# Start-up path of the first lookup table: id spreading through the PE, halved table load and split, padded id load, warm-up split

A Trainium2 kernel in raw Bass, reviewed for correctness before it was run.

## The reference

~~~python
import numpy as np
import jax
import jax.numpy as jnp
def _softmax(x, axis=-1):
    return jax.nn.softmax(x, axis=axis)
def _gelu(x):
    return jax.nn.gelu(x, approximate=True)
def _silu(x):
    return jax.nn.silu(x)
def _sigmoid(x):
    return jax.nn.sigmoid(x)
def _layernorm(x, axis=-1, eps=1e-05):
    m = jnp.mean(x, axis=axis, keepdims=True)
    v = jnp.var(x, axis=axis, keepdims=True)
    return (x - m) / jnp.sqrt(v + eps)
def _scatter_add(tgt, idx, src, axis=0):
    return tgt.at[idx].add(src)
def _segment_sum(src, seg, n):
    return jax.ops.segment_sum(src, seg, n)
kernel_name = 'mk_dlrm_tower_d1_rec_r8_9a555a'
def setup_inputs(seed: int=0):
    np.random.seed(seed)
    _w = jnp.asarray
    def _rec_inputs():
        import jax
        import jax.numpy as jnp
        _tk = jax.random.key(seed)
        ids = jnp.stack([jax.random.randint(jax.random.fold_in(_tk, 200 + f), (512,), 0, v, jnp.int32) for f, v in enumerate([125000, 1000, 12500, 12500, 1250, 1000, 1250, 12500, 1000, 1000, 1000, 1250, 1000, 1000, 1000, 12500, 1000, 12500, 1250, 1000, 1250, 12500, 12500, 1250, 1250, 1000])], axis=1)
        tbl_0 = 0.05 * jax.random.normal(jax.random.fold_in(_tk, 500 + 0), (125000, 128), jnp.float32)
        tbl_1 = 0.05 * jax.random.normal(jax.random.fold_in(_tk, 500 + 1), (1000, 128), jnp.float32)
        tbl_2 = 0.05 * jax.random.normal(jax.random.fold_in(_tk, 500 + 2), (12500, 128), jnp.float32)
        tbl_3 = 0.05 * jax.random.normal(jax.random.fold_in(_tk, 500 + 3), (12500, 128), jnp.float32)
        tbl_4 = 0.05 * jax.random.normal(jax.random.fold_in(_tk, 500 + 4), (1250, 128), jnp.float32)
        tbl_5 = 0.05 * jax.random.normal(jax.random.fold_in(_tk, 500 + 5), (1000, 128), jnp.float32)
        tbl_6 = 0.05 * jax.random.normal(jax.random.fold_in(_tk, 500 + 6), (1250, 128), jnp.float32)
        tbl_7 = 0.05 * jax.random.normal(jax.random.fold_in(_tk, 500 + 7), (12500, 128), jnp.float32)
        tbl_8 = 0.05 * jax.random.normal(jax.random.fold_in(_tk, 500 + 8), (1000, 128), jnp.float32)
        tbl_9 = 0.05 * jax.random.normal(jax.random.fold_in(_tk, 500 + 9), (1000, 128), jnp.float32)
        tbl_10 = 0.05 * jax.random.normal(jax.random.fold_in(_tk, 500 + 10), (1000, 128), jnp.float32)
        tbl_11 = 0.05 * jax.random.normal(jax.random.fold_in(_tk, 500 + 11), (1250, 128), jnp.float32)
        tbl_12 = 0.05 * jax.random.normal(jax.random.fold_in(_tk, 500 + 12), (1000, 128), jnp.float32)
        tbl_13 = 0.05 * jax.random.normal(jax.random.fold_in(_tk, 500 + 13), (1000, 128), jnp.float32)
        tbl_14 = 0.05 * jax.random.normal(jax.random.fold_in(_tk, 500 + 14), (1000, 128), jnp.float32)
        tbl_15 = 0.05 * jax.random.normal(jax.random.fold_in(_tk, 500 + 15), (12500, 128), jnp.float32)
        tbl_16 = 0.05 * jax.random.normal(jax.random.fold_in(_tk, 500 + 16), (1000, 128), jnp.float32)
        tbl_17 = 0.05 * jax.random.normal(jax.random.fold_in(_tk, 500 + 17), (12500, 128), jnp.float32)
        tbl_18 = 0.05 * jax.random.normal(jax.random.fold_in(_tk, 500 + 18), (1250, 128), jnp.float32)
        tbl_19 = 0.05 * jax.random.normal(jax.random.fold_in(_tk, 500 + 19), (1000, 128), jnp.float32)
        tbl_20 = 0.05 * jax.random.normal(jax.random.fold_in(_tk, 500 + 20), (1250, 128), jnp.float32)
        tbl_21 = 0.05 * jax.random.normal(jax.random.fold_in(_tk, 500 + 21), (12500, 128), jnp.float32)
        tbl_22 = 0.05 * jax.random.normal(jax.random.fold_in(_tk, 500 + 22), (12500, 128), jnp.float32)
        tbl_23 = 0.05 * jax.random.normal(jax.random.fold_in(_tk, 500 + 23), (1250, 128), jnp.float32)
        tbl_24 = 0.05 * jax.random.normal(jax.random.fold_in(_tk, 500 + 24), (1250, 128), jnp.float32)
        tbl_25 = 0.05 * jax.random.normal(jax.random.fold_in(_tk, 500 + 25), (1000, 128), jnp.float32)
        _rk = jax.random.fold_in(_tk, 7)
        r_dense_x = -0.000514642 + 1.00011 * jax.random.normal(jax.random.fold_in(_rk, 101), (512, 128), jnp.float32)
        W_top1 = 0.0456912 * jax.random.normal(jax.random.fold_in(_tk, 801), (479, 512), jnp.float32)
        W_top2 = 0.0441942 * jax.random.normal(jax.random.fold_in(_tk, 802), (512, 256), jnp.float32)
        W_top3 = 0.0625 * jax.random.normal(jax.random.fold_in(_tk, 803), (256, 1), jnp.float32)
        b_top1 = jnp.zeros((512,), jnp.float32)
        b_top2 = jnp.zeros((256,), jnp.float32)
        return (r_dense_x, ids, tbl_0, tbl_1, tbl_2, tbl_3, tbl_4, tbl_5, tbl_6, tbl_7, tbl_8, tbl_9, tbl_10, tbl_11, tbl_12, tbl_13, tbl_14, tbl_15, tbl_16, tbl_17, tbl_18, tbl_19, tbl_20, tbl_21, tbl_22, tbl_23, tbl_24, tbl_25, W_top1, b_top1, W_top2, b_top2, W_top3)
    r_dense_x, ids, tbl_0, tbl_1, tbl_2, tbl_3, tbl_4, tbl_5, tbl_6, tbl_7, tbl_8, tbl_9, tbl_10, tbl_11, tbl_12, tbl_13, tbl_14, tbl_15, tbl_16, tbl_17, tbl_18, tbl_19, tbl_20, tbl_21, tbl_22, tbl_23, tbl_24, tbl_25, W_top1, b_top1, W_top2, b_top2, W_top3 = _rec_inputs()
    def _L0_rec_setup():
        import jax, jax.numpy as jnp
        import numpy as np
        F = 26
        D = 128
        B = 2048
        _TRIU_I, _TRIU_J = np.triu_indices(F + 1, k=1)
        _TRIU_I = jnp.asarray(_TRIU_I)
        _TRIU_J = jnp.asarray(_TRIU_J)
        key = jax.random.key(seed)
        k1, k2 = jax.random.split(key)
        sparse_x = jax.random.normal(k1, (B, F, D), dtype=jnp.float32)
        dense_x = jax.random.normal(k2, (B, D), dtype=jnp.float32)
        return {'sparse_x': sparse_x, 'dense_x': dense_x}
    _L0_rec_all = _L0_rec_setup()
    _L0_rec_in = {k: v for k, v in _L0_rec_all.items() if k in ()}
    del _L0_rec_all
    return {'r_dense_x': r_dense_x, 'ids': ids, 'tbl_0': tbl_0, 'tbl_1': tbl_1, 'tbl_2': tbl_2, 'tbl_3': tbl_3, 'tbl_4': tbl_4, 'tbl_5': tbl_5, 'tbl_6': tbl_6, 'tbl_7': tbl_7, 'tbl_8': tbl_8, 'tbl_9': tbl_9, 'tbl_10': tbl_10, 'tbl_11': tbl_11, 'tbl_12': tbl_12, 'tbl_13': tbl_13, 'tbl_14': tbl_14, 'tbl_15': tbl_15, 'tbl_16': tbl_16, 'tbl_17': tbl_17, 'tbl_18': tbl_18, 'tbl_19': tbl_19, 'tbl_20': tbl_20, 'tbl_21': tbl_21, 'tbl_22': tbl_22, 'tbl_23': tbl_23, 'tbl_24': tbl_24, 'tbl_25': tbl_25, 'W_top1': W_top1, 'b_top1': b_top1, 'W_top2': W_top2, 'b_top2': b_top2, 'W_top3': W_top3}
def reference(r_dense_x, ids, tbl_0, tbl_1, tbl_2, tbl_3, tbl_4, tbl_5, tbl_6, tbl_7, tbl_8, tbl_9, tbl_10, tbl_11, tbl_12, tbl_13, tbl_14, tbl_15, tbl_16, tbl_17, tbl_18, tbl_19, tbl_20, tbl_21, tbl_22, tbl_23, tbl_24, tbl_25, W_top1, b_top1, W_top2, b_top2, W_top3):
    import jax
    import jax.numpy as jnp
    def _L0_rec_ref(sparse_x, dense_x):
        import jax, jax.numpy as jnp
        import numpy as np
        F = 26
        D = 128
        B = 2048
        _TRIU_I, _TRIU_J = np.triu_indices(F + 1, k=1)
        _TRIU_I = jnp.asarray(_TRIU_I)
        _TRIU_J = jnp.asarray(_TRIU_J)
        combined = jnp.concatenate([sparse_x, dense_x[:, None, :]], axis=1)
        interact = jnp.einsum('bfd,bgd->bfg', combined, combined)
        return interact[:, _TRIU_I, _TRIU_J]
    e = jnp.stack([tbl_0[ids[:, 0]], tbl_1[ids[:, 1]], tbl_2[ids[:, 2]], tbl_3[ids[:, 3]], tbl_4[ids[:, 4]], tbl_5[ids[:, 5]], tbl_6[ids[:, 6]], tbl_7[ids[:, 7]], tbl_8[ids[:, 8]], tbl_9[ids[:, 9]], tbl_10[ids[:, 10]], tbl_11[ids[:, 11]], tbl_12[ids[:, 12]], tbl_13[ids[:, 13]], tbl_14[ids[:, 14]], tbl_15[ids[:, 15]], tbl_16[ids[:, 16]], tbl_17[ids[:, 17]], tbl_18[ids[:, 18]], tbl_19[ids[:, 19]], tbl_20[ids[:, 20]], tbl_21[ids[:, 21]], tbl_22[ids[:, 22]], tbl_23[ids[:, 23]], tbl_24[ids[:, 24]], tbl_25[ids[:, 25]]], axis=1)
    z = _L0_rec_ref(e, r_dense_x)
    z = z.reshape(z.shape[0], -1)
    h = jnp.concatenate([z, r_dense_x], axis=1)
    h = jnp.maximum(h @ W_top1 + b_top1, 0.0)
    h = jnp.maximum(h @ W_top2 + b_top2, 0.0)
    y = h @ W_top3
    return y
_drawn_inputs = setup_inputs
def setup_inputs(seed=0):
    import zlib
    import numpy as np
    out = dict(_drawn_inputs(seed))
    spreads = {'b_top1': (0.0, 0.1), 'b_top2': (0.0, 0.1)}
    factors = {}
    for name, (base, spread) in spreads.items():
        noise = np.random.default_rng([zlib.crc32(name.encode()), seed]).standard_normal(out[name].shape)
        drawn = base * np.exp(spread * noise) if base else spread * noise
        out[name] = jnp.asarray(drawn.astype(out[name].dtype))
    for name, factor in factors.items():
        out[name] = (out[name] * factor).astype(out[name].dtype)
    return out
~~~

## The kernel before

This version passed the check below.

~~~python
from contextlib import ExitStack
import concourse.bass as bass
from concourse import mybir
P = 128
B = 512
D = 128
NTAB = 26
F = NTAB + 1
DENSE = NTAB
PAIRS = F * (F - 1) // 2
N1, N2 = 512, 256
TILES = B // P
S = 32
SLOTS = P // S
BANK = 512
HALF = S // 2
C1, C2 = N1 // P, N2 // P
LOOKUP = [1, 5, 8, 9, 10, 12, 13, 14, 16, 19, 25]
NL = len(LOOKUP)
FULL = 10
LATER_T = 1
VOC = 1000
VC = 8
VK = VOC // VC
VM = VK // 16 * 16
VD = 3
ACHUNKS = [2, 3, 2, 2, 3] + [2] * (NL - 5)
ABEFORE = [sum(ACHUNKS[:_k]) for _k in range(NL + 1)]
AWAY = 3
RAW = 3
WARM = 12
LOC = VC // 2
ROWB = 3
RUN = 2
GATHER = [f for f in range(NTAB) if f not in LOOKUP] + LOOKUP[FULL:]
NGA = len(GATHER)
ORDER = GATHER + LOOKUP[:FULL] + [DENSE]
SLOT_OF = {f: n for n, f in enumerate(ORDER)}
GROUPS = [[4, 4, 4, 4], [4, 4, 4, 3], [4, 4, 4, 3], [4, 4, 4, 2, 1]]
GROUP_AT = [(_t, _g, sum(GROUPS[_t][:_g]), _m) for _t in range(TILES) for _g, _m in enumerate(GROUPS[_t])]
FIRST = [sum(len(_g) for _g in GROUPS[:_t]) for _t in range(TILES + 1)]
GROUPS_AFTER = {2: [0], 3: [1], 4: [2], 5: [3], 7: [4], 8: [5], 9: [6]}
DENSE_AFTER = 6
def first_tile(k):
    return 0 if k < FULL else LATER_T
FI = F - 1
GSIZE = [3, 3, 3, 3, 3, 3, 4, 4]
GFROM = [sum(GSIZE[:_g]) for _g in range(len(GSIZE))]
GPITCH = [_a + _m for _a, _m in zip(GFROM, GSIZE)]
GAT = [sum(_m * _p for _m, _p in zip(GSIZE[:_g], GPITCH)) for _g in range(len(GSIZE) + 1)]
ZC = 3
ZK = GAT[-1] // ZC
assert ZK * ZC == GAT[-1] and ZK <= P and sum(GSIZE) == FI
AHALF = 5
JPART = [0, GFROM[2], GFROM[AHALF], FI]
def pair_rows():
    row = {(a, b): a * (2 * F - a - 1) // 2 + b - a - 1 for a in range(F) for b in range(a + 1, F)}
    out = [None] * (ZC * P)
    for g, size in enumerate(GSIZE):
        for m in range(size):
            j = GFROM[g] + m + 1
            for i in range(j):
                c, n = divmod(GAT[g] + m * GPITCH[g] + i, ZK)
                out[c * P + n] = row[tuple(sorted((ORDER[i], ORDER[j])))]
    return out
def build(nc, denseT_in, ids, ids_lookup, tables, W1, W2, b1, b2w3_in, y):
    fp32 = mybir.dt.float32
    fp32r = mybir.dt.float32r
    u32 = mybir.dt.uint32
    i32 = mybir.dt.int32
    i16 = mybir.dt.int16
    ALU = mybir.AluOpType
    ACT = mybir.ActivationFunctionType
    with ExitStack() as ctx:
        def sb(name, shape, dt=fp32):
            return ctx.enter_context(nc.sbuf_tensor(name, shape, dt))
        def ps(name, shape):
            return ctx.enter_context(nc.psum_tensor(name, shape, fp32))
        def sem(name):
            return ctx.enter_context(nc.semaphore(name))
        ids_sb = sb("ids_sb", [P, TILES, NTAB], i32)
        ids_bc = sb("ids_bc", [P, NL, B], i16)
        rows = sb("rows", [P, ROWB, NGA, D])
        ident = sb("ident", [P, P])
        ident_r = sb("ident_r", [P, P], fp32r)
        vnr_i = sb("vnr_i", [P, VC], i32)
        vnr = sb("vnr", [P, VC])
        table_raw = sb("table_raw", [VK, RAW, VC, D])
        table_hi = sb("table_hi", [VK, 2, VC, D], fp32r)
        table_lo = sb("table_lo", [VK, 2, VC, D], fp32r)
        onehot = sb("onehot", [VK, 2, VC, B], fp32r)
        away = sb("away", [VK, 2, AWAY, B])
        featT = sb("featT", [P, TILES, P // RUN, F, RUN])
        denseT = sb("denseT", [P, TILES, P])
        gramT = sb("gramT", [P, FI, S])
        z = sb("z", [P, 2, GAT[-1]])
        zT = sb("zT", [P, ZC, 2, P])
        w1 = sb("w1", [P, ZC + 1, N1])
        w2 = sb("w2", [P, C1, N2])
        b1c = sb("b1c", [P, C1])
        b2w3 = sb("b2w3", [P, 2, N2])
        h1T = sb("h1T", [P, 2, C1, P])
        h2b = sb("h2b", [P, N2])
        h2w = sb("h2w", [P, N2])
        y_sb = sb("y_sb", [P, TILES])
        ps_tp = [ps(f"ps_tp{i}", [P, 4, P]) for i in range(2)]
        ps_gram = ps("ps_gram", [P, 2, BANK])
        ps_z = ps("ps_z", [P, BANK // P, P])
        ps_h1 = [ps(f"ps_h1{i}", [P, TILES, P]) for i in range(2)]
        ps_h2_bank = ps("ps_h2", [P, BANK])
        vnr_ps = ps_z[0:VK, BANK // P - 1, 0:VC]
        last_z = [ps_tp[0][:, 0, :], ps_z[:, 1, :], ps_gram[:, 0, 0:P]]
        ps_h2 = [ps_h2_bank[:, 0:N2]] * (TILES - 1) + [ps_tp[1][:, 0:2, :].rearrange("p a b -> p (a b)")]
        table_bank = [ps_gram[:, k % 2, :] for k in range(FULL)] + [ps_h2_bank]
        ids_in = sem("ids_in")
        bc_in = [sem(f"bc_in_{k}") for k in range(NL)]
        dense_in = sem("dense_in")
        dense_used = sem("dense_used")
        w1_in = sem("w1_in")
        w1_dense_in = sem("w1_dense_in")
        w2_in = sem("w2_in")
        small_in = sem("small_in")
        raw_in = [sem(f"raw_in_{i}") for i in range(RAW)]
        ident_zero = sem("ident_zero")
        ident_ready = sem("ident_ready")
        ident_r_ready = sem("ident_r_ready")
        vnr_ready = sem("vnr_ready")
        vnr_copied = sem("vnr_copied")
        rows_in = [[sem(f"rows_in_{t}_{g}") for g in range(len(GROUPS[t]))] for t in range(TILES)]
        hi_done = sem("hi_done")
        lo_done = sem("lo_done")
        onehot_dve = sem("onehot_dve")
        away_done = sem("away_done")
        warm_done = sem("warm_done")
        onehot_act = sem("onehot_act")
        table_done = sem("table_done")
        table_used = sem("table_used")
        group_done = sem("group_done")
        group_used = sem("group_used")
        gram_done = sem("gram_done")
        gramT_done = sem("gramT_done")
        z_done = sem("z_done")
        z_act = sem("z_act")
        ztp_done = sem("ztp_done")
        zT_done = sem("zT_done")
        ztp_last = sem("ztp_last")
        zT_act = sem("zT_act")
        zT_dve = sem("zT_dve")
        h1_done = sem("h1_done")
        h1_relu = sem("h1_relu")
        h2_done = sem("h2_done")
        h2_biased = sem("h2_biased")
        y_ready = sem("y_ready")
        y_out = sem("y_out")
        def square(g):
            return gramT[:, GFROM[g]:GFROM[g] + GSIZE[g], 0:GPITCH[g]]
        def packed(t, g):
            return z[:, t % 2, GAT[g]:GAT[g + 1]].rearrange("p (j i) -> p j i", i=GPITCH[g])
        def ids_of(k):
            return ids_bc[0:VK, k, first_tile(k) * P:B]
        def h1_of(t, n):
            if t < TILES - 1:
                return ps_h1[t % 2][:, n, :]
            return ps_h1[1 - n // (C1 // 2)][:, n % (C1 // 2), :]
        def spread(k):
            return ids_lookup[:, k * B:(k + 1) * B].broadcast_to([P, B])
        block = ctx.enter_context(nc.Block())
        @block.sync
        def _(sp):
            def load_table(k):
                src = tables[LOOKUP[k]].rearrange("(k c) d -> k c d", c=VC)
                if k >= RAW:
                    sp.wait_ge(hi_done, k - RAW + 1)
                    sp.wait_ge(lo_done, 2 * (k - RAW + 1))
                sp.dma_start(table_raw[0:VM, k % RAW], src[0:VM]).then_inc(raw_in[k % RAW], 16)
                sp.dma_start(table_raw[VM:VK, k % RAW], src[VM:VK]).then_inc(raw_in[k % RAW], 16)
            def spread_ids(k):
                sp.dma_start(ids_bc[:, k, :], spread(k)).then_inc(bc_in[k], 16)
            def load_w1(c):
                sp.dma_start(w1[:, c, :], W1[:, c, :]).then_inc(w1_in, 16)
            def load_w2(c):
                sp.dma_start(w2[:, 2 * c:2 * c + 2, :], W2[:, 2 * c:2 * c + 2, :]).then_inc(w2_in, 16)
            sp.dma_start(ids_sb[:, :, :], ids.rearrange("(p t) f -> p t f", t=TILES)).then_inc(ids_in, 16)
            load_table(0)
            spread_ids(1)
            load_table(1)
            spread_ids(2)
            load_table(2)
            spread_ids(3)
            load_table(3)
            spread_ids(4)
            for k in range(RAW + 1, NL):
                load_table(k)
                if k < NL - 1:
                    spread_ids(k + 1)
                if k == RAW + 1:
                    sp.dma_start(denseT[:, :, :], denseT_in.rearrange("d (t p) -> d t p", p=P)).then_inc(dense_in, 16)
                if k == RAW + 2:
                    sp.dma_start(w1[:, ZC, :], W1[:, ZC, :]).then_inc(w1_dense_in, 16)
            for c in range(ZC):
                load_w1(c)
            sp.dma_start(b1c[:, :], b1).then_inc(small_in, 16)
            for c in range(C1 // 2):
                load_w2(c)
            sp.dma_start(b2w3[:, :, :].rearrange("p a n -> p (a n)"), b2w3_in.broadcast_to([P, 2 * N2])).then_inc(small_in, 16)
            sp.wait_ge(y_ready, TILES)
            with nc.allow_non_contiguous_dma(reason="four results of a sample row are 16 bytes"):
                sp.dma_start(y.rearrange("(p t) o -> p (t o)", t=TILES), y_sb[:, :]).then_inc(y_out, 16)
            sp.wait_ge(y_out, 16)
        @block.gpsimd
        def _(pool):
            nc.gpsimd.memset(ident[:, :], 0.0).then_inc(ident_zero, 1)
            nc.gpsimd.iota(vnr_i[:, :], pattern=[[1, VC]], base=0, channel_multiplier=VC).then_inc(vnr_ready, 1)
            pool.wait_ge(ident_zero, 1)
            nc.gpsimd.affine_select(out=ident[:, :], in_=ident[:, :], compare_op=ALU.not_equal, fill=1.0,
                                    base=0, pattern=[[-1, P]], channel_multiplier=1).then_inc(ident_ready, 1)
            pool.wait_ge(ids_in, 16)
            for t in range(TILES):
                if t >= ROWB:
                    pool.wait_ge(group_done, FIRST[t - ROWB + 1])
                for g, count in enumerate(GROUPS[t]):
                    at = sum(GROUPS[t][:g])
                    for n in range(at, at + count):
                        f = GATHER[n]
                        nc.gpsimd.indirect_dma_start(
                            out=rows[:, t % ROWB, n, :], out_offset=None, in_=tables[f],
                            in_offset=bass.IndirectOffsetOnAxis(ap=ids_sb[:, t, f:f + 1].bitcast(u32), axis=0),
                        ).then_inc(rows_in[t][g], 16)
        @block.tensor
        def _(pe):
            def keep_busy(count):
                for _ in range(count):
                    nc.tensor.matmul(ps_h1[0][:, 0:ZC, :], ident_r[:, :],
                                     ident_r[:, :].rearrange("k (o p) -> k o p", o=1).broadcast_to([P, ZC, P]),
                                     start=True, stop=True)
            def lookup(k):
                if 2 <= k < FULL:
                    pe.wait_ge(table_used, k - 1)
                at = first_tile(k) * P
                pe.wait_ge(hi_done, k + 1)
                for n in range(2 * VC):
                    part, c = (n // VC, n % VC) if k == 0 else (n % 2, n // 2)
                    if c in (0, VD) and part == 0:
                        pe.wait_ge(onehot_dve, 2 * k + c // VD + 1)
                    if c == VC - ACHUNKS[k] and part == 0:
                        pe.wait_ge(onehot_act, k + 1)
                    if c in (0, LOC) and part == 1:
                        pe.wait_ge(lo_done, 2 * k + c // LOC + 1)
                    last = nc.tensor.matmul(table_bank[k][:, at:B], (table_hi, table_lo)[part][:, k % 2, c, :],
                                            onehot[:, k % 2, c, at:B], start=n == 0, stop=n == 2 * VC - 1)
                last.then_inc(table_done, 1)
            def transpose_group(n):
                t, g, at, m = GROUP_AT[n]
                if n >= 2:
                    pe.wait_ge(group_used, n - 1)
                pe.wait_ge(rows_in[t][g], 16 * m)
                for k in range(m):
                    last = nc.tensor.transpose(ps_tp[n % 2][:, k, :], rows[:, t % ROWB, at + k, :], ident[:, :])
                last.then_inc(group_done, 1)
            def gram(t, bank):
                if bank == 0:
                    pe.wait_ge(group_used, FIRST[t + 1])
                    pe.wait_ge(table_used, FULL if t < LATER_T else NL)
                    pe.wait_ge(dense_used, 1 if t == 0 else 2)
                    if t >= 1:
                        pe.wait_ge(gramT_done, t)
                for k in range(HALF):
                    for s in range(SLOTS):
                        p = s * S + bank * HALF + k
                        last = nc.tensor.matmul(ps_gram[s * S:s * S + FI, bank, k * FI:(k + 1) * FI], featT[:, t, p // RUN, 0:FI, p % RUN],
                                                featT[:, t, p // RUN, 1:F, p % RUN], start=True, stop=True, tile_position=(0, s * S))
                last.then_inc(gram_done, 1)
            def transpose_z(t):
                pe.wait_ge(z_done, t + 1)
                if t >= 1:
                    pe.wait_ge(zT_done, t)
                for c in range(ZC):
                    last = nc.tensor.transpose(ps_z[0:ZK, c, :], z[:, t % 2, c * ZK:(c + 1) * ZK], ident[:, :])
                last.then_inc(ztp_done, 1)
            def transpose_last_z(c):
                t = TILES - 1
                if c == 0:
                    pe.wait_ge(z_act, AHALF)
                else:
                    pe.wait_ge(z_done, t + c)
                if c == 1:
                    pe.wait_ge(zT_done, t)
                nc.tensor.transpose(last_z[c][0:ZK], z[:, t % 2, c * ZK:(c + 1) * ZK], ident[:, :]).then_inc(ztp_last, 1)
            def layer1_dense(t, columns=range(C1)):
                if t == 0:
                    pe.wait_ge(dense_in, 16)
                    pe.wait_ge(w1_dense_in, 16)
                elif 2 <= t < TILES - 1 or columns[-1] < C1 // 2:
                    pe.wait_ge(h1_relu, C1 * (t - 1))
                elif t == TILES - 1:
                    pe.wait_ge(h1_relu, C1 * t)
                for n in columns:
                    nc.tensor.matmul(h1_of(t, n), w1[:, ZC, n * P:(n + 1) * P], denseT[:, t, :],
                                     start=n == 0 or t == TILES - 1 and n == C1 // 2, stop=False)
            def layer1_pairs(t, c, columns=range(C1)):
                for n in columns:
                    last = nc.tensor.matmul(h1_of(t, n), w1[0:ZK, c, n * P:(n + 1) * P], zT[0:ZK, c, t % 2, :],
                                            start=False, stop=c == ZC - 1 and n == columns[-1])
                if c == ZC - 1:
                    last.then_inc(h1_done, 1)
            def pairs(t):
                if t == 0:
                    pe.wait_ge(w1_in, 16 * ZC)
                pe.wait_ge(zT_done, t + 1)
                for c in range(ZC):
                    layer1_pairs(t, c)
            def layer2(t):
                if t == 0:
                    pe.wait_ge(w2_in, 16 * C1 // 2)
                elif t < TILES - 1:
                    pe.wait_ge(y_ready, t)
                for c in range(C1):
                    pe.wait_ge(h1_relu, C1 * t + c + 1)
                    last = nc.tensor.matmul(ps_h2[t], h1T[:, t % 2, c, :], w2[:, c, :],
                                            start=c == 0 and t < TILES - 1, stop=c == C1 - 1)
                last.then_inc(h2_done, 1)
            def bias_last():
                pe.wait_ge(group_used, FIRST[TILES])
                nc.tensor.matmul(ps_h2[TILES - 1], ident[:, :], b2w3[:, 0, :], start=True, stop=False)
            pe.wait_ge(ident_r_ready, 1)
            keep_busy(WARM)
            pe.wait_ge(ident_ready, 1)
            for k in range(FULL):
                lookup(k)
                for n in GROUPS_AFTER.get(k, []):
                    transpose_group(n)
                if k == DENSE_AFTER:
                    layer1_dense(0)
            gram(0, 0)
            lookup(FULL)
            gram(0, 1)
            transpose_group(FIRST[2] - 1)
            layer1_dense(1)
            transpose_group(FIRST[2])
            transpose_z(0)
            transpose_group(FIRST[2] + 1)
            pairs(0)
            gram(1, 0)
            layer2(0)
            gram(1, 1)
            layer1_dense(2)
            transpose_group(FIRST[2] + 2)
            transpose_z(1)
            transpose_group(FIRST[2] + 3)
            pairs(1)
            gram(2, 0)
            layer2(1)
            gram(2, 1)
            layer1_dense(TILES - 1, range(C1 // 2))
            transpose_group(FIRST[3])
            transpose_group(FIRST[3] + 1)
            transpose_z(2)
            pe.wait_ge(zT_done, TILES - 1)
            for c in range(ZC):
                layer1_pairs(2, c)
                transpose_group(FIRST[3] + 2 + c)
            t = TILES - 1
            gram(t, 0)
            layer2(t - 1)
            gram(t, 1)
            layer1_dense(t, range(C1 // 2, C1))
            bias_last()
            for c in range(ZC):
                transpose_last_z(c)
                if c == 1:
                    pe.wait_ge(zT_act, 1)
                    layer1_pairs(t, 0)
            for c in range(1, ZC):
                pe.wait_ge(zT_dve, c)
                for half in range(2):
                    layer1_pairs(t, c, range(half * C1 // 2, (half + 1) * C1 // 2))
            layer2(t)
        @block.scalar
        def _(act):
            def split_hi(k):
                act.wait_ge(raw_in[k % RAW], 32 * (k // RAW + 1))
                if k >= 2:
                    act.wait_ge(table_done, k - 1)
                nc.scalar.copy(table_hi[:, k % 2], table_raw[:, k % RAW]).then_inc(hi_done, 1)
            def write_away(k):
                act.wait_ge(bc_in[k], 16)
                if k >= 2:
                    act.wait_ge(onehot_act, k - 1)
                at = first_tile(k) * P
                for a in range(ACHUNKS[k]):
                    c = VC - ACHUNKS[k] + a
                    nc.scalar.activation(away[:, k % 2, a, at:B], ids_of(k), ACT.Abs,
                                         scale=-1.0, bias=vnr[0:VK, c:c + 1]).then_inc(away_done, 1)
            def write_onehot(k):
                if k >= 2:
                    act.wait_ge(table_done, k - 1)
                at = first_tile(k) * P
                act.wait_ge(away_done, ABEFORE[k + 1])
                nc.scalar.activation(onehot[:, k % 2, VC - ACHUNKS[k]:VC, at:B], away[:, k % 2, 0:ACHUNKS[k], at:B], ACT.Relu,
                                     scale=-1.0, bias=1.0).then_inc(onehot_act, 1)
            def copy_table(k):
                t = first_tile(k)
                act.wait_ge(table_done, k + 1)
                nc.scalar.copy(featT[:, t:TILES, :, SLOT_OF[LOOKUP[k]], :].rearrange("d t p r -> d (t p) r"),
                               table_bank[k][:, t * P:B].rearrange("d (p r) -> d p r", r=RUN)).then_inc(table_used, 1)
            def copy_dense(tiles):
                act.wait_ge(dense_in, 16)
                nc.scalar.copy(featT[:, tiles, :, SLOT_OF[DENSE], :].rearrange("d t p r -> d (t p) r"),
                               denseT[:, tiles, :].rearrange("d t (p r) -> d (t p) r", r=RUN)).then_inc(dense_used, 1)
            def copy_group(n):
                t, g, at, m = GROUP_AT[n]
                act.wait_ge(group_done, n + 1)
                nc.scalar.copy(featT[:, t, :, at:at + m, :].rearrange("d p f r -> d f p r"),
                               ps_tp[n % 2][:, 0:m, :].rearrange("d f (p r) -> d f p r", r=RUN)).then_inc(group_used, 1)
            def relu1(t):
                if t == 0:
                    act.wait_ge(small_in, 32)
                for n in range(C1):
                    if n == 0:
                        act.wait_ge(h1_done, t + 1)
                    elif n == C1 // 2 and t == TILES - 1:
                        act.wait_ge(h1_done, t + 2)
                    nc.scalar.activation(h1T[:, t % 2, n, :], h1_of(t, n), ACT.Relu,
                                         bias=b1c[:, n:n + 1]).then_inc(h1_relu, 1)
            act.dma_start(ids_bc[:, 0, :], spread(0)).then_inc(bc_in[0], 16)
            act.wait_ge(vnr_copied, 1)
            nc.scalar.activation(away[:, 0, 0, 0:VC], vnr[0:VK, :], ACT.Abs).then_inc(warm_done, 1)
            act.wait_ge(warm_done, 1)
            write_away(0)
            write_onehot(0)
            split_hi(0)
            write_away(1)
            split_hi(1)
            for k in range(1, FULL):
                write_onehot(k)
                if k == FULL - 1:
                    copy_dense(slice(0, 1))
                write_away(k + 1)
                split_hi(k + 1)
                copy_table(k - 1)
                for n in GROUPS_AFTER.get(k - 1, []):
                    copy_group(n)
            write_onehot(FULL)
            copy_table(FULL - 1)
            for n in GROUPS_AFTER[FULL - 1]:
                copy_group(n)
            copy_table(FULL)
            copy_dense(slice(1, TILES))
            for n in range(FIRST[2] - 1, FIRST[2] + 2):
                copy_group(n)
            relu1(0)
            copy_group(FIRST[2] + 2)
            copy_group(FIRST[2] + 3)
            relu1(1)
            for n in range(FIRST[3], FIRST[4]):
                copy_group(n)
            relu1(2)
            t = TILES - 1
            act.wait_ge(ztp_done, t - 1)
            for g in range(AHALF):
                act.wait_ge(gramT_done, t + (1 if g < 2 else 2))
                nc.scalar.copy(packed(t, g), square(g)).then_inc(z_act, 1)
            act.wait_ge(ztp_last, 1)
            act.wait_ge(h1_done, t - 1)
            nc.scalar.copy(zT[0:ZK, 0, t % 2, :], last_z[0][0:ZK]).then_inc(zT_act, 1)
            relu1(t)
        @block.vector
        def _(dve):
            def split_lo(k, c):
                dve.wait_ge(hi_done, k + 1)
                if k >= 2:
                    dve.wait_ge(table_done, k - 1)
                nc.vector.tensor_tensor(table_lo[:, k % 2, c:c + LOC], table_raw[:, k % RAW, c:c + LOC],
                                        table_hi[:, k % 2, c:c + LOC].bitcast(fp32), ALU.subtract).then_inc(lo_done, 1)
            def write_onehot(k, c):
                dve.wait_ge(bc_in[k], 16)
                if k >= 2:
                    dve.wait_ge(table_done, k - 1)
                at = first_tile(k) * P
                end = VD if c == 0 else VC - ACHUNKS[k]
                part = [VK, end - c, B - at]
                nc.vector.tensor_tensor(
                    onehot[:, k % 2, c:end, at:B],
                    ids_of(k).rearrange("k (o b) -> k o b", o=1).broadcast_to(part),
                    vnr_ps[:, c:end].rearrange("k (c o) -> k c o", o=1).broadcast_to(part),
                    ALU.is_equal).then_inc(onehot_dve, 1)
            def table(k):
                write_onehot(k, 0)
                split_lo(k, 0)
                write_onehot(k, VD)
                split_lo(k, LOC)
            def transpose_gram(t, low=0, high=FI):
                dve.wait_ge(gram_done, 2 * (t + 1))
                if t >= 1:
                    dve.wait_ge(z_done, t)
                nc.vector.transpose(gramT[:, low:high, :],
                                    ps_gram[:, :, 0:HALF * FI].rearrange("p b (q j) -> p j b q", j=FI)[:, low:high]
                                    ).then_inc(gramT_done, 1)
            def pack_pairs(t, groups=range(len(GSIZE))):
                dve.wait_ge(gramT_done, t + (3 if t == TILES - 1 else 1))
                if t >= 2:
                    dve.wait_ge(ztp_done, t - 1)
                for g in groups:
                    last = nc.vector.tensor_copy(packed(t, g), square(g))
                last.then_inc(z_done, 1)
            def copy_zT(t):
                dve.wait_ge(ztp_done, t + 1)
                if t >= 2:
                    dve.wait_ge(h1_done, t - 1)
                nc.vector.tensor_copy(zT[0:ZK, :, t % 2, :], ps_z[0:ZK, 0:ZC, :]).then_inc(zT_done, 1)
            def copy_last_zT(c):
                t = TILES - 1
                dve.wait_ge(ztp_last, c + 1)
                dve.wait_ge(h1_done, t - 1)
                nc.vector.tensor_copy(zT[0:ZK, c, t % 2, :], last_z[c][0:ZK]).then_inc(zT_dve, 1)
            def finish(t):
                dve.wait_ge(h2_done, t + 1)
                if t == 0:
                    dve.wait_ge(small_in, 32)
                src = ps_h2[t]
                if t < TILES - 1:
                    if t >= 1:
                        dve.wait_ge(y_ready, t)
                    nc.vector.tensor_tensor(h2b[:, :], ps_h2[t], b2w3[:, 0, :], ALU.add).then_inc(h2_biased, 1)
                    dve.wait_ge(h2_biased, t + 1)
                    src = h2b[:, :]
                nc.vector.scalar_tensor_tensor(h2w[:, :], src, 0.0, b2w3[:, 1, :], op0=ALU.max, op1=ALU.mult,
                                               accum_out=y_sb[:, t:t + 1]).then_inc(y_ready, 1)
            dve.wait_ge(vnr_ready, 1)
            nc.vector.tensor_copy(vnr[:, :], vnr_i[:, :]).then_inc(vnr_copied, 1)
            nc.vector.tensor_copy(vnr_ps, vnr_i[0:VK, :]).then_inc(vnr_copied, 1)
            dve.wait_ge(ident_ready, 1)
            nc.vector.tensor_copy(ident_r[:, :], ident[:, :]).then_inc(ident_r_ready, 1)
            dve.wait_ge(vnr_copied, 2)
            write_onehot(0, 0)
            write_onehot(0, VD)
            split_lo(0, 0)
            split_lo(0, LOC)
            for k in range(1, NL):
                table(k)
            transpose_gram(0)
            pack_pairs(0)
            copy_zT(0)
            finish(0)
            transpose_gram(1)
            pack_pairs(1)
            copy_zT(1)
            finish(1)
            transpose_gram(2)
            pack_pairs(2)
            copy_zT(2)
            finish(2)
            for low, high in zip(JPART, JPART[1:]):
                transpose_gram(TILES - 1, low, high)
            pack_pairs(TILES - 1, range(AHALF, AHALF + 2))
            pack_pairs(TILES - 1, range(AHALF + 2, len(GSIZE)))
            copy_last_zT(1)
            copy_last_zT(2)
            finish(TILES - 1)
_INS = ["denseT", "ids", "ids_lookup"] + [f"tbl_{i}" for i in range(NTAB)] + ["W1", "W2", "b1", "b2w3"]
def kernel(**inputs):
    import numpy as _np
    import concourse.bacc as _bacc
    from concourse import mybir as _mybir
    from concourse.bass_utils import run_bass_kernel_spmd as _run
    a = {name: _np.ascontiguousarray(value) for name, value in inputs.items()}
    a["denseT"] = a["r_dense_x"].reshape(P, TILES, D).transpose(2, 1, 0).reshape(D, B)
    by_feature = a["ids"].reshape(P, TILES, NTAB).transpose(2, 1, 0)[_np.array(LOOKUP)]
    a["ids_lookup"] = _np.ascontiguousarray(by_feature).view(_np.int16).reshape(1, NL * B, 2)[:, :, 0]
    rows = pair_rows()
    w1 = _np.zeros(((ZC + 1) * P, N1), _np.float32)
    kept = _np.array([n for n, r in enumerate(rows) if r is not None])
    w1[kept] = a["W_top1"][_np.array([r for r in rows if r is not None])]
    w1[ZC * P:] = a["W_top1"][PAIRS:]
    a["W1"] = w1.reshape(ZC + 1, P, N1).transpose(1, 0, 2)
    a["W2"] = a["W_top2"].reshape(C1, P, N2).transpose(1, 0, 2)
    a["b1"] = a["b_top1"].reshape(C1, P).T
    a["b2w3"] = _np.concatenate([a["b_top2"], a["W_top3"][:, 0]]).reshape(1, 2 * N2)
    nc = _bacc.Bacc("TRN2", target_bir_lowering=False, num_devices=1)
    arrays, aps = {}, []
    for name in _INS:
        x = _np.ascontiguousarray(a[name])
        arrays[f"in_{name}"] = x
        aps.append(nc.dram_tensor(f"in_{name}", x.shape, _mybir.dt.from_np(x.dtype), kind="ExternalInput").ap())
    y = nc.dram_tensor("out_y", (B, 1), _mybir.dt.float32, kind="ExternalOutput").ap()
    build(nc, aps[0], aps[1], aps[2], aps[3:3 + NTAB], *aps[3 + NTAB:], y)
    r = _run(nc, [arrays], core_ids=[0])
    return r.results[0]["out_y"]
~~~

## The change

The change shortens the time before the first one-hot lookup can run. The ids of the first lookup table are no longer broadcast to 128 partitions by DMA. One 1 KiB row is loaded, cast to fp16, and spread over 125 partitions by two K=1 matmuls with a row of ones, into one PSUM bank for VectorE and another for ScalarE. The first table arrives and is split in two halves so that the first matmuls can begin on the first half, and the id matrix is padded on the host to 32 columns for a plain contiguous load.

~~~diff
--- before.py
+++ after.py
@@ -27,9 +27,10 @@
 ACHUNKS = [2, 3, 2, 2, 3] + [2] * (NL - 5)
 ABEFORE = [sum(ACHUNKS[:_k]) for _k in range(NL + 1)]
 AWAY = 3
 RAW = 3
-WARM = 12
+WARM = [5, 12]
+IDP = 32
 LOC = VC // 2
 ROWB = 3
 RUN = 2
 GATHER = [f for f in range(NTAB) if f not in LOOKUP] + LOOKUP[FULL:]
@@ -77,10 +78,13 @@
         def ps(name, shape):
             return ctx.enter_context(nc.psum_tensor(name, shape, fp32))
         def sem(name):
             return ctx.enter_context(nc.semaphore(name))
-        ids_sb = sb("ids_sb", [P, TILES, NTAB], i32)
-        ids_bc = sb("ids_bc", [P, NL, B], i16)
+        ids_sb = sb("ids_sb", [P, TILES, IDP], i32)
+        ids_row = sb("ids_row", [1, B], i16)
+        ids_row_f = sb("ids_row_f", [1, B], mybir.dt.float16)
+        ones_f = sb("ones_f", [1, P], mybir.dt.float16)
+        ids_bc = sb("ids_bc", [P, NL - 1, B], i16)
         rows = sb("rows", [P, ROWB, NGA, D])
         ident = sb("ident", [P, P])
         ident_r = sb("ident_r", [P, P], fp32r)
         vnr_i = sb("vnr_i", [P, VC], i32)
@@ -108,13 +112,21 @@
         ps_z = ps("ps_z", [P, BANK // P, P])
         ps_h1 = [ps(f"ps_h1{i}", [P, TILES, P]) for i in range(2)]
         ps_h2_bank = ps("ps_h2", [P, BANK])
         vnr_ps = ps_z[0:VK, BANK // P - 1, 0:VC]
+        ids_ps = ps_h2_bank[0:VK, :]
+        ids_ps_act = ps_h1[1][0:VK, :, :].rearrange("k t p -> k (t p)")
         last_z = [ps_tp[0][:, 0, :], ps_z[:, 1, :], ps_gram[:, 0, 0:P]]
         ps_h2 = [ps_h2_bank[:, 0:N2]] * (TILES - 1) + [ps_tp[1][:, 0:2, :].rearrange("p a b -> p (a b)")]
         table_bank = [ps_gram[:, k % 2, :] for k in range(FULL)] + [ps_h2_bank]
         ids_in = sem("ids_in")
-        bc_in = [sem(f"bc_in_{k}") for k in range(NL)]
+        row_in = sem("row_in")
+        row_cast = sem("row_cast")
+        ones_ready = sem("ones_ready")
+        ids_spread = sem("ids_spread")
+        raw_first = sem("raw_first")
+        hi_first = sem("hi_first")
+        bc_in = [sem(f"bc_in_{k}") for k in range(1, NL)]
         dense_in = sem("dense_in")
         dense_used = sem("dense_used")
         w1_in = sem("w1_in")
         w1_dense_in = sem("w1_dense_in")
@@ -156,9 +168,9 @@
             return gramT[:, GFROM[g]:GFROM[g] + GSIZE[g], 0:GPITCH[g]]
         def packed(t, g):
             return z[:, t % 2, GAT[g]:GAT[g + 1]].rearrange("p (j i) -> p j i", i=GPITCH[g])
         def ids_of(k):
-            return ids_bc[0:VK, k, first_tile(k) * P:B]
+            return ids_bc[0:VK, k - 1, first_tile(k) * P:B]
         def h1_of(t, n):
             if t < TILES - 1:
                 return ps_h1[t % 2][:, n, :]
             return ps_h1[1 - n // (C1 // 2)][:, n % (C1 // 2), :]
@@ -168,20 +180,29 @@
         @block.sync
         def _(sp):
             def load_table(k):
                 src = tables[LOOKUP[k]].rearrange("(k c) d -> k c d", c=VC)
+                if k == 0:
+                    h = slice(0, LOC)
+                    sp.dma_start(table_raw[0:VM, 0, h], src[0:VM, h]).then_inc(raw_first, 16)
+                    sp.dma_start(table_raw[VM:VK, 0, h], src[VM:VK, h]).then_inc(raw_first, 16)
+                    h = slice(LOC, VC)
+                    sp.dma_start(table_raw[0:VM, 0, h], src[0:VM, h]).then_inc(raw_in[0], 16)
+                    sp.dma_start(table_raw[VM:VK, 0, h], src[VM:VK, h]).then_inc(raw_in[0], 16)
+                    return
                 if k >= RAW:
                     sp.wait_ge(hi_done, k - RAW + 1)
                     sp.wait_ge(lo_done, 2 * (k - RAW + 1))
                 sp.dma_start(table_raw[0:VM, k % RAW], src[0:VM]).then_inc(raw_in[k % RAW], 16)
                 sp.dma_start(table_raw[VM:VK, k % RAW], src[VM:VK]).then_inc(raw_in[k % RAW], 16)
             def spread_ids(k):
-                sp.dma_start(ids_bc[:, k, :], spread(k)).then_inc(bc_in[k], 16)
+                sp.dma_start(ids_bc[:, k - 1, :], spread(k)).then_inc(bc_in[k - 1], 16)
             def load_w1(c):
                 sp.dma_start(w1[:, c, :], W1[:, c, :]).then_inc(w1_in, 16)
             def load_w2(c):
                 sp.dma_start(w2[:, 2 * c:2 * c + 2, :], W2[:, 2 * c:2 * c + 2, :]).then_inc(w2_in, 16)
-            sp.dma_start(ids_sb[:, :, :], ids.rearrange("(p t) f -> p t f", t=TILES)).then_inc(ids_in, 16)
+            sp.dma_start(ids_sb[:, :, :], ids).then_inc(ids_in, 16)
+            sp.wait_ge(ids_in, 16)
             load_table(0)
             spread_ids(1)
             load_table(1)
             spread_ids(2)
@@ -209,8 +230,9 @@
             sp.wait_ge(y_out, 16)
         @block.gpsimd
         def _(pool):
             nc.gpsimd.memset(ident[:, :], 0.0).then_inc(ident_zero, 1)
+            nc.gpsimd.memset(ones_f[:, :], 1.0).then_inc(ones_ready, 1)
             nc.gpsimd.iota(vnr_i[:, :], pattern=[[1, VC]], base=0, channel_multiplier=VC).then_inc(vnr_ready, 1)
             pool.wait_ge(ident_zero, 1)
             nc.gpsimd.affine_select(out=ident[:, :], in_=ident[:, :], compare_op=ALU.not_equal, fill=1.0,
                                     base=0, pattern=[[-1, P]], channel_multiplier=1).then_inc(ident_ready, 1)
@@ -236,11 +258,13 @@
             def lookup(k):
                 if 2 <= k < FULL:
                     pe.wait_ge(table_used, k - 1)
                 at = first_tile(k) * P
-                pe.wait_ge(hi_done, k + 1)
+                pe.wait_ge(*((hi_first, 1) if k == 0 else (hi_done, k + 1)))
                 for n in range(2 * VC):
                     part, c = (n // VC, n % VC) if k == 0 else (n % 2, n // 2)
+                    if k == 0 and n == LOC:
+                        pe.wait_ge(hi_done, 1)
                     if c in (0, VD) and part == 0:
                         pe.wait_ge(onehot_dve, 2 * k + c // VD + 1)
                     if c == VC - ACHUNKS[k] and part == 0:
                         pe.wait_ge(onehot_act, k + 1)
@@ -322,9 +346,14 @@
             def bias_last():
                 pe.wait_ge(group_used, FIRST[TILES])
                 nc.tensor.matmul(ps_h2[TILES - 1], ident[:, :], b2w3[:, 0, :], start=True, stop=False)
             pe.wait_ge(ident_r_ready, 1)
-            keep_busy(WARM)
+            keep_busy(WARM[0])
+            pe.wait_ge(ones_ready, 1)
+            pe.wait_ge(row_cast, 1)
+            nc.tensor.matmul(ids_ps, ones_f[:, 0:VK], ids_row_f[:, :], start=True, stop=True).then_inc(ids_spread, 1)
+            nc.tensor.matmul(ids_ps_act, ones_f[:, 0:VK], ids_row_f[:, :], start=True, stop=True).then_inc(ids_spread, 1)
+            keep_busy(WARM[1])
             pe.wait_ge(ident_ready, 1)
             for k in range(FULL):
                 lookup(k)
                 for n in GROUPS_AFTER.get(k, []):
@@ -377,20 +406,29 @@
             layer2(t)
         @block.scalar
         def _(act):
             def split_hi(k):
+                if k == 0:
+                    act.wait_ge(raw_first, 32)
+                    nc.scalar.copy(table_hi[:, 0, 0:LOC], table_raw[:, 0, 0:LOC]).then_inc(hi_first, 1)
+                    act.wait_ge(raw_in[0], 32)
+                    nc.scalar.copy(table_hi[:, 0, LOC:VC], table_raw[:, 0, LOC:VC]).then_inc(hi_done, 1)
+                    return
                 act.wait_ge(raw_in[k % RAW], 32 * (k // RAW + 1))
                 if k >= 2:
                     act.wait_ge(table_done, k - 1)
                 nc.scalar.copy(table_hi[:, k % 2], table_raw[:, k % RAW]).then_inc(hi_done, 1)
             def write_away(k):
-                act.wait_ge(bc_in[k], 16)
+                if k == 0:
+                    act.wait_ge(ids_spread, 2)
+                else:
+                    act.wait_ge(bc_in[k - 1], 16)
                 if k >= 2:
                     act.wait_ge(onehot_act, k - 1)
                 at = first_tile(k) * P
                 for a in range(ACHUNKS[k]):
                     c = VC - ACHUNKS[k] + a
-                    nc.scalar.activation(away[:, k % 2, a, at:B], ids_of(k), ACT.Abs,
+                    nc.scalar.activation(away[:, k % 2, a, at:B], ids_ps_act if k == 0 else ids_of(k), ACT.Abs,
                                          scale=-1.0, bias=vnr[0:VK, c:c + 1]).then_inc(away_done, 1)
             def write_onehot(k):
                 if k >= 2:
                     act.wait_ge(table_done, k - 1)
@@ -421,9 +459,9 @@
                     elif n == C1 // 2 and t == TILES - 1:
                         act.wait_ge(h1_done, t + 2)
                     nc.scalar.activation(h1T[:, t % 2, n, :], h1_of(t, n), ACT.Relu,
                                          bias=b1c[:, n:n + 1]).then_inc(h1_relu, 1)
-            act.dma_start(ids_bc[:, 0, :], spread(0)).then_inc(bc_in[0], 16)
+            act.dma_start(ids_row[:, :], ids_lookup[:, 0:B]).then_inc(row_in, 16)
             act.wait_ge(vnr_copied, 1)
             nc.scalar.activation(away[:, 0, 0, 0:VC], vnr[0:VK, :], ACT.Abs).then_inc(warm_done, 1)
             act.wait_ge(warm_done, 1)
             write_away(0)
@@ -466,24 +504,27 @@
             relu1(t)
         @block.vector
         def _(dve):
             def split_lo(k, c):
-                dve.wait_ge(hi_done, k + 1)
+                dve.wait_ge(*((hi_first, 1) if k == 0 and c == 0 else (hi_done, k + 1)))
                 if k >= 2:
                     dve.wait_ge(table_done, k - 1)
                 nc.vector.tensor_tensor(table_lo[:, k % 2, c:c + LOC], table_raw[:, k % RAW, c:c + LOC],
                                         table_hi[:, k % 2, c:c + LOC].bitcast(fp32), ALU.subtract).then_inc(lo_done, 1)
             def write_onehot(k, c):
-                dve.wait_ge(bc_in[k], 16)
+                if k == 0:
+                    dve.wait_ge(ids_spread, 1)
+                else:
+                    dve.wait_ge(bc_in[k - 1], 16)
                 if k >= 2:
                     dve.wait_ge(table_done, k - 1)
                 at = first_tile(k) * P
                 end = VD if c == 0 else VC - ACHUNKS[k]
                 part = [VK, end - c, B - at]
                 nc.vector.tensor_tensor(
                     onehot[:, k % 2, c:end, at:B],
-                    ids_of(k).rearrange("k (o b) -> k o b", o=1).broadcast_to(part),
-                    vnr_ps[:, c:end].rearrange("k (c o) -> k c o", o=1).broadcast_to(part),
+                    (ids_ps if k == 0 else ids_of(k)).rearrange("k (o b) -> k o b", o=1).broadcast_to(part),
+                    (vnr[0:VK] if k == 0 else vnr_ps)[:, c:end].rearrange("k (c o) -> k c o", o=1).broadcast_to(part),
                     ALU.is_equal).then_inc(onehot_dve, 1)
             def table(k):
                 write_onehot(k, 0)
                 split_lo(k, 0)
@@ -530,8 +571,10 @@
             nc.vector.tensor_copy(vnr[:, :], vnr_i[:, :]).then_inc(vnr_copied, 1)
             nc.vector.tensor_copy(vnr_ps, vnr_i[0:VK, :]).then_inc(vnr_copied, 1)
             dve.wait_ge(ident_ready, 1)
             nc.vector.tensor_copy(ident_r[:, :], ident[:, :]).then_inc(ident_r_ready, 1)
+            dve.wait_ge(row_in, 16)
+            nc.vector.tensor_copy(ids_row_f[:, :], ids_row[:, :]).then_inc(row_cast, 1)
             dve.wait_ge(vnr_copied, 2)
             write_onehot(0, 0)
             write_onehot(0, VD)
             split_lo(0, 0)
@@ -564,10 +607,13 @@
     from concourse import mybir as _mybir
     from concourse.bass_utils import run_bass_kernel_spmd as _run
     a = {name: _np.ascontiguousarray(value) for name, value in inputs.items()}
     a["denseT"] = a["r_dense_x"].reshape(P, TILES, D).transpose(2, 1, 0).reshape(D, B)
+    padded = _np.zeros((P, TILES, IDP), a["ids"].dtype)
+    padded[:, :, :NTAB] = a["ids"].reshape(P, TILES, NTAB)
     by_feature = a["ids"].reshape(P, TILES, NTAB).transpose(2, 1, 0)[_np.array(LOOKUP)]
     a["ids_lookup"] = _np.ascontiguousarray(by_feature).view(_np.int16).reshape(1, NL * B, 2)[:, :, 0]
+    a["ids"] = padded
     rows = pair_rows()
     w1 = _np.zeros(((ZC + 1) * P, N1), _np.float32)
     kept = _np.array([n for n, r in enumerate(rows) if r is not None])
     w1[kept] = a["W_top1"][_np.array([r for r in rows if r is not None])]
~~~

## The check

The check is the build for the chip, then a run in the instruction-level simulator with its race detector on. The run must end, and the outputs must be finite and agree with the reference within bounds. The ways it can end:

A. it passes
B. a data race: two accesses to the same memory (SBUF, PSUM or DRAM) that nothing orders, a PSUM bank conflict among them
C. a semaphore race: a wait that different increments can meet, or an increment or clear that is not ordered with a wait and can change what the wait sees
D. deadlock or hang: instructions wait on each other for ever, whether the build finds the cycle, the simulator stops, or the run times out
E. NaN or inf turns up in an output or on the way
F. wrong values: finite, but they differ from the reference by more than the check allows
G. a read of memory that was never written or still holds another tile's data, or an access out of bounds
H. the build refuses the kernel: no space, an operand or instruction that the hardware rules do not allow, or a check of the builder such as low-precision accumulation
I. the chip stops the program with an error

## The review, before the run

**PSUM banks borrowed for the ids (most risk).** The eight banks are all allocated, so the ids live in banks that have later owners.
- `ids_ps` is `ps_h2_bank`. PE writes it, and VectorE reads it after `dve.wait_ge(ids_spread, 1)`. The next writer is `lookup(FULL)`. By then PE has passed `onehot_dve` >= 1 and >= 2 inside `lookup(0)`, so both VectorE reads are finished.
- `ids_ps_act` is `ps_h1[1]`. ScalarE reads it after `ids_spread` >= 2. The next writer is `layer1_dense(1)`, which has no wait of its own, because t=1 matches none of its branches. The order comes from `lookup(0)`: the Abs activations raise `away_done`, ScalarE waits for `ABEFORE[1]` = 2, then raises `onehot_act`, and PE waits for 1 at c = 6. That closes the chain.
- `keep_busy` writes only `ps_h1[0]`, so the warm-up after the spread touches neither bank being read. VectorE and ScalarE read different banks.

**Written-bits.** The spread matmuls set bits in both banks. `layer1_dense(1)` sets start at n = 0 over all 128 partitions, which clears the whole bank, so n = 1..3 overwrite. The old version already relied on this when it reused `ps_h1`. `lookup(FULL)` also starts at n = 0.

**Semaphore counts.**
- `ids_spread` has two increments from PE, in order. Waits for 1 and for 2 match the existing use of `vnr_copied`.
- `raw_first` gets 16+16 and is waited at 32. `raw_in[0]` still gets 32 for table 0, then 64 at k = 3, as `32 * (k // RAW + 1)` expects.
- `hi_done` still rises once per table, for k = 0 after the second half. `lookup(0)` starts on `hi_first` and waits for `hi_done` at n = 4, which is part 0, c = 4, the first chunk of the second half.
- `split_lo(0, 0)` waits for `hi_first`, and `split_lo(0, LOC)` for `hi_done`.
- `bc_in` and `ids_bc` are both indexed k-1, for k = 1..10 at writer and reader. `ids_of(0)` is never evaluated, because the conditional expressions skip it.

**Reuse of `table_raw` slot 0.** `load_table(3)` waits for `hi_done` >= 1 and `lo_done` >= 2. The first-half ScalarE copy precedes the second on the same engine, and it is also ordered through `hi_first`, `split_lo` and `lo_done`.

**Deadlock.** The chain is ScalarE DMA, `row_in`, VectorE cast, `row_cast`, PE spread, then VectorE and ScalarE. VectorE raises `ident_r_ready` before it waits for the row, and PE needs only that, `ones_ready` and `row_cast`. GpSimd waits for none of these. SP's new wait on `ids_in` follows its own DMA. No cycle exists.

**Operands.** The spread matmul has K = 1, M = 125, N = 512, with an fp32 output of exactly one bank. The k = 0 compare takes ids from PSUM and `vnr[0:VK]` from SBUF. The Trainium skill's PSUM page allows one PSUM tensor input per VectorE instruction, and this choice of `vnr` over `vnr_ps` keeps to that. `vnr` is ordered by `vnr_copied` >= 2 on VectorE.

**Uninitialised reads.** The spread writes partitions 0..124, columns 0..511; readers take exactly that. `ones_f` is wholly set. Padded id columns are zero and never indexed.

**Numerics.** Ids are below 1000, exact in fp16, and 1.0 × id with one term is exact in fp32. Equality and Relu(1 − |v − id|) therefore give exact one-hots.

**Host side.** `ids_lookup` is computed before `a["ids"] = padded`, and the (p, t) row order is unchanged.

**Space.** SBUF comes to about 199.8 KB per partition, about 1.4 KB more than the passing version and below the roughly 208 KiB usable.

The place that deserves the least trust is `layer1_dense(1)` overwriting `ps_h1[1]` on a purely transitive order. The builder's acceptance of the fp16 K=1 matmul comes next.

Chances: A 92%, B 3%, C 1%, D 1%, E 0.5%, F 0.5%, G 0.5%, H 1%, I 0.5%.

Forecast: A.

## The result

The version passed the check. It also gave the right result on a Trainium2 chip.

## An earlier try

An earlier version of this change failed with a data race:

~~~text
PsumBankConflict: PSUM bank conflict (core 0): Activation READ(ps_h2) and the earlier DVE READ(ps_h2) both use PSUM bank 7, partitions 0-31, and nothing orders them: the earlier instruction is DVE instruction #6 and engine Activation is only synchronized with DVE instructions through #4. Two engines may not access one 2048-byte PSUM bank within the same 32-partition quadrant at the same time, reads included and whether or not their bytes overlap (here partitions 0-124 on DVE and 0-124 on Activation): the bank is one single-ported RAM per partition and the hardware does not arbitrate. On trn2 the NEFF runs to completion and NRT reports TRAINIUM_NC_ERROR_TYPE_PSUM_COLLISION (NRT_EXEC_COMPLETED_WITH_ERR, code 1004), a colliding read can return corrupted data and a colliding Activation or DVE write is mostly dropped; measured for every pairing of a PE write, an Activation read or write and a DVE read or write in one block, clean across quadrants and across banks. Order the two with a semaphore wait, or put them on different banks. (neuron-cc's scheduler fences such pairs, in a pass concourse does not run; Tile serializes the accesses to each PSUM bank.)
[cut]
~~~

From that version to this one:

~~~diff
--- before.py
+++ after.py
@@ -114,6 +114,7 @@
         ps_h2_bank = ps("ps_h2", [P, BANK])
         vnr_ps = ps_z[0:VK, BANK // P - 1, 0:VC]
         ids_ps = ps_h2_bank[0:VK, :]
+        ids_ps_act = ps_h1[1][0:VK, :, :].rearrange("k t p -> k (t p)")
         last_z = [ps_tp[0][:, 0, :], ps_z[:, 1, :], ps_gram[:, 0, 0:P]]
         ps_h2 = [ps_h2_bank[:, 0:N2]] * (TILES - 1) + [ps_tp[1][:, 0:2, :].rearrange("p a b -> p (a b)")]
         table_bank = [ps_gram[:, k % 2, :] for k in range(FULL)] + [ps_h2_bank]
@@ -168,8 +169,6 @@
         def packed(t, g):
             return z[:, t % 2, GAT[g]:GAT[g + 1]].rearrange("p (j i) -> p j i", i=GPITCH[g])
         def ids_of(k):
-            if k == 0:
-                return ids_ps
             return ids_bc[0:VK, k - 1, first_tile(k) * P:B]
         def h1_of(t, n):
             if t < TILES - 1:
@@ -352,6 +351,7 @@
             pe.wait_ge(ones_ready, 1)
             pe.wait_ge(row_cast, 1)
             nc.tensor.matmul(ids_ps, ones_f[:, 0:VK], ids_row_f[:, :], start=True, stop=True).then_inc(ids_spread, 1)
+            nc.tensor.matmul(ids_ps_act, ones_f[:, 0:VK], ids_row_f[:, :], start=True, stop=True).then_inc(ids_spread, 1)
             keep_busy(WARM[1])
             pe.wait_ge(ident_ready, 1)
             for k in range(FULL):
@@ -419,7 +419,7 @@
                 nc.scalar.copy(table_hi[:, k % 2], table_raw[:, k % RAW]).then_inc(hi_done, 1)
             def write_away(k):
                 if k == 0:
-                    act.wait_ge(ids_spread, 1)
+                    act.wait_ge(ids_spread, 2)
                 else:
                     act.wait_ge(bc_in[k - 1], 16)
                 if k >= 2:
@@ -427,7 +427,7 @@
                 at = first_tile(k) * P
                 for a in range(ACHUNKS[k]):
                     c = VC - ACHUNKS[k] + a
-                    nc.scalar.activation(away[:, k % 2, a, at:B], ids_of(k), ACT.Abs,
+                    nc.scalar.activation(away[:, k % 2, a, at:B], ids_ps_act if k == 0 else ids_of(k), ACT.Abs,
                                          scale=-1.0, bias=vnr[0:VK, c:c + 1]).then_inc(away_done, 1)
             def write_onehot(k):
                 if k >= 2:
@@ -522,7 +522,7 @@
                 part = [VK, end - c, B - at]
                 nc.vector.tensor_tensor(
                     onehot[:, k % 2, c:end, at:B],
-                    ids_of(k).rearrange("k (o b) -> k o b", o=1).broadcast_to(part),
+                    (ids_ps if k == 0 else ids_of(k)).rearrange("k (o b) -> k o b", o=1).broadcast_to(part),
                     (vnr[0:VK] if k == 0 else vnr_ps)[:, c:end].rearrange("k (c o) -> k c o", o=1).broadcast_to(part),
                     ALU.is_equal).then_inc(onehot_dve, 1)
             def table(k):
~~~

## Which parts matter

Each of these was run through the same check:

- the change without its part at lines 178 to 243 (from `sp.dma_start(ids_bc[:, k, :], spread(k)).then_inc(bc_in[k], 16)`) of the kernel before: was refused by the build ("ValueError: Input dims and shape must have the same length. input_dims = [["p", "t"], ["f"]], input_shape = [128, 4, 32] /   line 628, in kernel: build(nc, aps[0], aps[1], aps[2], aps[3:3 + NTAB], *aps[3 + NTAB:], y) /   line 180, in build: @block.sync")

## Why

**Two readers of the spread ids.** For the first table, VectorE compares the ids and ScalarE takes the Abs of id minus row number, with nothing ordering one against the other. In the earlier try both read `ids_ps`, which is `ps_h2_bank`. The detector stopped with `PsumBankConflict`: "Activation READ(ps_h2) and the earlier DVE READ(ps_h2) both use PSUM bank 7". The message says that reads are included.

This version does not order the two readers. It runs a second spread matmul into `ids_ps_act`, a view of `ps_h1[1]`, and ScalarE waits with `act.wait_ge(ids_spread, 2)`. VectorE may start at `dve.wait_ge(ids_spread, 1)`, because the second matmul then writes another bank. That move is the whole difference between the failing version and the passing one.

The choice of bank matters. `keep_busy(WARM[1])` follows the spread and writes `ps_h1[0]`. Ids placed there could be overwritten, or collide, while ScalarE reads them (not run).

**Later owners of the two banks.**
- `ps_h1[1]` is next written by `layer1_dense(1)`, which matches none of its wait branches. The order was made earlier. ScalarE raises `onehot_act` only after `act.wait_ge(away_done, ABEFORE[k + 1])`, which is 2 for k = 0, and PE waits for `onehot_act` >= 1 at c = 6 of `lookup(0)`.
- `ps_h2_bank` is next written by `lookup(FULL)`. PE has by then waited for `onehot_dve` >= 2 in `lookup(0)`, so both VectorE reads are done.
- Both owners begin with a start matmul over 128 partitions, so the written-bits left by the spread are cleared.

**PSUM inputs of the compare.** For k = 0 the ids come from PSUM, so the row numbers come from `vnr[0:VK]` in SBUF. Keeping `vnr_ps` there would give one VectorE instruction two PSUM tensor inputs; the Trainium skill's PSUM page says that the second is then read as zeros (not run).

**The halved table.** The first half has its own semaphores, `raw_first` and `hi_first`. `raw_in[0]` therefore still counts 32 for table 0 and 64 once table 3 has arrived, and `hi_done` still rises once per table.

In `lookup(0)` the chunks run c = 0 to 7 for the high part, so `if k == 0 and n == LOC` waits at c = 4, the first chunk of the second half. Raising `hi_done` on both halves would have put the count one ahead of every later wait (not run). `load_table(3)` overwrites slot 0 only after `hi_done` >= 1 and `lo_done` >= 2, which cover both ScalarE copies and both VectorE subtractions.

**Numbers.** Ids are below 1000 and exact in fp16, and each product has one term, 1.0 times the id. A bf16 row would round many ids above 256 (not run).

**Padded ids.** The array passed in is now [128, 4, 32], and `sp.dma_start(ids_sb[:, :, :], ids)` takes it whole. Leaving out the block that holds this line made the build refuse the old two-dimension `rearrange`. This shows only that the host change and the load belong together, because the build stopped there.

**Not settled.** No run isolates the new SP wait on `ids_in`, the warm-up counts or the halved load. The later-owner chains are read from code, and the passing check agrees with them.

## On a chip

The version also gave the right result on a Trainium2 chip, so what stays open is whether it is faster, since no timing is shown. A single right run would not by itself prove the banks are kept apart, because the Trainium skill's PSUM page reports that collisions depend on overlap in time; that assurance rests on the code and the detector.

## The review in hindsight

The forecast was right. The deciding step is the PSUM section: it names both borrowed banks, traces each to its next writer, and ends with "VectorE and ScalarE read different banks." The earlier try confirms that this is the property that separates failure from success.

One real weakness is emphasis. That sentence stands as an afterthought, without saying that two reads of one bank already conflict or that nothing orders these two readers. The place given the least trust was instead "`layer1_dense(1)` overwriting `ps_h1[1]` on a purely transitive order", whose chain the review had already closed through `away_done` and `onehot_act`. The review also did not say why the second matmul is there, although the line `act.wait_ge(ids_spread, 2)` beside `dve.wait_ge(ids_spread, 1)` shows two engines released independently.

The counts for `raw_in[0]`, `hi_done` and `bc_in`, the single PSUM input of the compare and the SBUF total all hold.

## What to carry to other kernels

When data that two engines read moves from SBUF into PSUM, check the readers against each other as well as against the writer: two engines' unordered reads of one bank and quadrant are a conflict. Either order them or give each its own bank, and then trace each borrowed bank to its next writer and to any filler work that runs meanwhile. Check as well that no VectorE instruction has gained a second PSUM tensor input.
